# A change to a kernel

A Trainium2 kernel in raw Bass. Each change is traced through the code before it is run; then its result is given, and at the end why.

## The reference

~~~python
import numpy as np
import jax
import jax.numpy as jnp
def _softmax(x, axis=-1):
    return jax.nn.softmax(x, axis=axis)
def _gelu(x):
    return jax.nn.gelu(x, approximate=True)
def _silu(x):
    return jax.nn.silu(x)
def _sigmoid(x):
    return jax.nn.sigmoid(x)
def _layernorm(x, axis=-1, eps=1e-05):
    m = jnp.mean(x, axis=axis, keepdims=True)
    v = jnp.var(x, axis=axis, keepdims=True)
    return (x - m) / jnp.sqrt(v + eps)
def _scatter_add(tgt, idx, src, axis=0):
    return tgt.at[idx].add(src)
def _segment_sum(src, seg, n):
    return jax.ops.segment_sum(src, seg, n)
kernel_name = 'mk_adj_resnorm_d1_adj_r2_c579a3'
def setup_inputs(seed: int=0):
    np.random.seed(seed)
    _w = jnp.asarray
    def _rec_inputs():
        import jax
        import jax.numpy as jnp
        _gk = jax.random.key(seed)
        x = -0.0002928 + 1 * jax.random.normal(jax.random.fold_in(_gk, 1), (4096, 256), jnp.float32)
        _a = jax.random.bernoulli(jax.random.fold_in(_gk, 2), 0.00195312, (4096, 4096))
        _a = jnp.logical_or(_a, jnp.swapaxes(_a, -1, -2))
        _a = jnp.logical_or(_a, jnp.eye(4096, dtype=bool))
        _af = _a.astype(jnp.float32)
        _af = _af * jax.random.uniform(jax.random.fold_in(_gk, 3), (4096, 4096), jnp.float32, 0.05, 5.41998)
        adj = _af
        return (x, adj)
    x, adj = _rec_inputs()
    def _L0_gnn_setup():
        import jax, jax.numpy as jnp
        import numpy as np
        N = 4096
        D = 256
        EPS = 1e-12
        key = jax.random.key(seed)
        k1, k2 = jax.random.split(key)
        cur = jax.random.normal(k1, (N, D), dtype=jnp.float32)
        incidence_m = jax.random.normal(k2, (N, N), dtype=jnp.float32)
        return {'cur': cur, 'incidence_m': incidence_m}
    _L0_gnn_all = _L0_gnn_setup()
    _L0_gnn_in = {k: v for k, v in _L0_gnn_all.items() if k in ()}
    del _L0_gnn_all
    return {'x': x, 'adj': adj}
def reference(x, adj):
    import jax
    import jax.numpy as jnp
    def _L0_gnn_ref(cur, incidence_m):
        import jax, jax.numpy as jnp
        import numpy as np
        N = 4096
        D = 256
        EPS = 1e-12
        mask = incidence_m > 0
        head = jax.lax.stop_gradient(mask.astype(incidence_m.dtype))
        head = head / jnp.maximum(jnp.sqrt(jnp.sum(head * head, axis=-1, keepdims=True)), EPS)
        inc = incidence_m + head
        edge_fea = inc @ cur
        edge_degree = jnp.sum(inc, axis=-1, keepdims=True)
        return edge_fea / edge_degree
    x = _layernorm(x + _L0_gnn_ref(x, adj), axis=-1)
    return x
_drawn_inputs = setup_inputs
def setup_inputs(seed=0):
    import zlib
    import numpy as np
    out = dict(_drawn_inputs(seed))
    spreads = {}
    factors = {}
    for name, (base, spread) in spreads.items():
        noise = np.random.default_rng([zlib.crc32(name.encode()), seed]).standard_normal(out[name].shape)
        drawn = base * np.exp(spread * noise) if base else spread * noise
        out[name] = jnp.asarray(drawn.astype(out[name].dtype))
    for name, factor in factors.items():
        out[name] = (out[name] * factor).astype(out[name].dtype)
    return out
~~~

## The kernel

This version passes the check below. Lines that stand in the diff are not repeated here, as marked.

~~~python
import concourse.bass as bass
from concourse import mybir
from contextlib import ExitStack
def gnn_resnorm_kernel(nc: bass.Bass, x: bass.AP, adj: bass.AP, out: bass.AP):
    fp32 = mybir.dt.float32
    fp32r = mybir.dt.float32r
    bf16 = mybir.dt.bfloat16
    ALU = mybir.AluOpType
    ACT = mybir.ActivationFunctionType
    P = 128
    N, D = x.shape
    TILES = N // P
    SQ = 32
    G = P // SQ
    COLS = N // G
    B = COLS // SQ
    NATIVE = 6
    SPLIT = B - NATIVE
    EPS = 1e-5
    SIGN_SCALE = 2.0 ** 60
    SIGN_BIAS = -2.0 ** -90
    FOUR_DMAS = 16 * G
    PORT_ORDER = [0, 2, 1, 3]
    adj_v = adj.rearrange("(t q r) (g c) -> t g r q c", q=G, r=SQ, g=G)
    x_v = x.rearrange("(g b j) d -> g j b d", g=G, j=SQ)
    x_rows = x.rearrange("(t p) d -> t p d", p=P)
    out_rows = out.rearrange("(t p) d -> t p d", p=P)
    ctx = ExitStack()
    with ctx:
        def sb(name, shape, dt):
            return ctx.enter_context(nc.sbuf_tensor(name, shape, dt))
        def pb(name, shape, dt):
            return ctx.enter_context(nc.psum_tensor(name, shape, dt))
        def sem(name):
            return ctx.enter_context(nc.semaphore(name))
        raw = sb("raw", [P, 2, G, COLS], fp32)
        inc = sb("inc", [P, G, COLS], fp32)
        incT = sb("incT", [P, 2, B, G, SQ], fp32)
        x_split = sb("x_split", [P, SPLIT, 2, D], fp32r)
        x_native = sb("x_native", [P, NATIVE, D], fp32)
        inc_split0 = sb("inc_split0", [P, 2, SPLIT, G, SQ], fp32r)
        with nc.sbuf_tensor("x_stage", [P, SPLIT, D], fp32) as x_stage:
            pass
        inc_split1 = sb("inc_split1", [P, 2, SPLIT, G, SQ], fp32r)
        inc_split = [inc_split0, inc_split1]
        rows = sb("rows", [P, 7, D], fp32)
        xres = rows[:, 0:2, :]
        y_main = rows[:, 2, :]
        y = rows[:, 3:5, :]
        result = rows[:, 5:7, :]
        sign_out = sb("sign_out", [P, COLS], bf16)
        part_sums = sb("part_sums", [P, 2, 2, G], fp32)
        count = sb("count", [P, 2, G], fp32)
        norm = sb("norm", [P, 2, G], fp32)
        half = sb("half", [P, G], fp32)
        minus_half = sb("minus_half", [P, 1], fp32)
        sign_bias = sb("sign_bias", [P, 1], fp32)
        table_load = sb("table_load", [P, 1], fp32)
        quad_sum = sb("quad_sum", [P, P], fp32)
        own_quarter = sb("own_quarter", [P, G], fp32)
        deg_pick = sb("deg_pick", [P, G], fp32)
        deg = sb("deg", [P, 1], fp32)
        rdeg = sb("rdeg", [P, 1], fp32)
        stats = sb("stats", [P, 6], fp32)
        stats_seen = sb("stats_seen", [P, 1], fp32)
        mean_var = sb("mean_var", [P, 2, 2], fp32)
        var_eps = sb("var_eps", [P, 2], fp32)
        rstd = sb("rstd", [P, 2], fp32)
# ... lines 69 to 88 stand in the diff
        scaled_ready = sem("scaled_ready")
        inc_ready = sem("inc_ready")
        incT_ready = sem("incT_ready")
        hi_by_act = sem("hi_by_act")
        hi_by_pool = sem("hi_by_pool")
        lo_by_pool = sem("lo_by_pool")
        native_done = sem("native_done")
        hi_used = sem("hi_used")
        edge_ready = sem("edge_ready")
        dve_step = sem("dve_step")
        y_ready = sem("y_ready")
        var_ready = sem("var_ready")
        rstd_ready = sem("rstd_ready")
        result_ready = sem("result_ready")
        stored = [sem(f"stored{s}") for s in range(2)]
        block = ctx.enter_context(nc.Block())
# ... lines 105 to 112 stand in the diff
            return x_split[:, X_AT[c]:X_AT[c + 1], h, :]
        def x_staged(c):
            return x_stage[:, X_AT[c]:X_AT[c + 1], :]
        def hi_of(s, q):
            return inc_split[s][:, 0, :, q, :]
        def lo_of(s, q):
            return inc_split[s][:, 1, :, q, :]
        def steps_to(t):
            return 5 * t - FIRST_SPLIT if t >= FIRST_SPLIT else 4 * t
        def load_piece(eng, t, s, k, g):
            eng.dma_start(raw[SQ * g:SQ * (g + 1), s, k, :], adj_v[t, g, :, k, :]).then_inc(raw_in[s][k], 16)
        @block.sync
        def _(sp):
            def load_quarter(t, s, k, reuse):
                if reuse:
                    sp.wait_ge(inc_ready, G * t - 2 * G + k + 1)
                for g in PORT_ORDER:
                    load_piece(sp, t, s, k, g)
            def load_residual(t, s, reuse):
                if reuse:
                    sp.wait_ge(y_ready, t - 1)
                sp.dma_start(xres[:, s, :], x_rows[t]).then_inc(xres_in[s], 16)
            def store(t, s):
                sp.wait_ge(result_ready, t + 1)
                sp.dma_start(out_rows[t], result[:, s, :]).then_inc(stored[s], 16)
            for k in range(G):
                for g in (0, 1):
                    load_piece(sp, 0, 0, k, g)
            for g in PORT_ORDER:
                sp.dma_start(x_native[SQ * g:SQ * (g + 1), :, :], x_v[g, :, SPLIT:B, :]).then_inc(x_native_in, 16)
            for k in range(G):
                load_quarter(1, 1, k, False)
            for c in range(4):
                for g in PORT_ORDER:
                    sp.dma_start(x_stage[SQ * g:SQ * (g + 1), X_AT[c]:X_AT[c + 1], :],
                                 x_v[g, :, X_AT[c]:X_AT[c + 1], :]).then_inc(x_in[c], 16)
            for s in range(2):
                load_residual(s, s, False)
            for s in range(2):
                for k in range(G):
                    load_quarter(2 + s, s, k, True)
            with sp.Fori(2, PAIRS) as u:
                for s in range(2):
                    t = 2 * u + s
                    for k in range(G):
                        load_quarter(t, s, k, True)
                    store(t - 4, s)
                    load_residual(t - 2, s, True)
            for s in range(2):
                store(TILES - 4 + s, s)
                load_residual(TILES - 2 + s, s, True)
            for s in range(2):
                store(TILES - 2 + s, s)
            for s in range(2):
# ... lines 167 to 186 stand in the diff
                if reuse and not staged:
# ... lines 188 to 206 stand in the diff
                if signs1:
                    scale_quarter(t + 1, 1 - s, 0)
                if signs2:
# ... lines 210 to 244 stand in the diff
            tile(TILES - 1, 1, PAIRS - 1, signs1=False, signs2=False)
        @block.gpsimd
        def _(pool):
            nc.gpsimd.memset(quad_sum[:, :], 0.0).then_inc(const_step, 1)
            nc.gpsimd.memset(half[:, :], 0.5)
            nc.gpsimd.memset(minus_half[:, :], -0.5)
            nc.gpsimd.memset(sign_bias[:, :], SIGN_BIAS)
            nc.gpsimd.memset(own_quarter[:, :], 0.0).then_inc(const_step, 1)
            pool.wait_ge(const_step, 2)
            for g in range(G):
                v = quad_sum[:, :].rearrange("p (g j) -> p g j", g=G)
                nc.gpsimd.affine_select(out=v, in_=v, compare_op=ALU.not_equal, fill=0.5, base=-SQ * g,
                                        pattern=[[0, G], [-1, SQ]], channel_multiplier=1).then_inc(const_step, 1)
                pool.wait_ge(const_step, 3 + g)
            for g in range(G):
# ... lines 260 to 266 stand in the diff
                nc.gpsimd.tensor_tensor(rstd[:, s:s + 1], var_eps[:, s:s + 1], minus_half[:, :],
                                        ALU.pow).then_inc(rstd_ready, 1)
            def low_quarter(t, s, q, reuse=False, behind=None):
                if reuse:
                    pool.wait_ge(edge_ready, t - 1)
                if behind is not None:
                    pool.wait_ge(incT_ready, G * t + behind + 1)
                t_split = t - FIRST_SPLIT
                if q in ACT_HI:
                    pool.wait_ge(hi_by_act, len(ACT_HI) * t_split + ACT_HI.index(q) + 1)
                else:
                    pool.wait_ge(hi_by_pool, len(POOL_HI) * t_split + POOL_HI.index(q) + 1)
                nc.gpsimd.tensor_tensor(lo_of(s, q), incT[:, s, 0:SPLIT, q, :], hi_of(s, q).bitcast(fp32),
                                        ALU.subtract).then_inc(lo_by_pool, 1)
# ... lines 281 to 313 stand in the diff
            tile(TILES - 2, 0)
            tile(TILES - 1, 1, more=False)
            for s in range(2):
                rstd_of(TILES - 2 + s, s)
        @block.vector
        def _(dve):
            def split_x_lo(c):
# ... lines 321 to 339 stand in the diff
                                               accum_out=part_sums[:, s, 0, q:q + 1]).then_inc(inc_ready, 1)
            def transpose_quarter(t, s, q, slot_split=True, reuse_slot=True):
                if q == 0:
                    if slot_split:
                        dve.wait_ge(lo_by_pool, G * (t - FIRST_SPLIT) - G)
                    elif reuse_slot:
                        dve.wait_ge(edge_ready, t - 1)
                    if slot_split:
                        dve.wait_ge(native_done, t - 1 - FIRST_SPLIT)
                dve.wait_ge(inc_ready, G * t + q + 1)
                nc.vector.transpose(incT[:, s, :, q, :],
                                    inc[:, q, :].rearrange("p (b j) -> p b j", j=SQ)).then_inc(incT_ready, 1)
            def residual(t, s, u, native=False):
                def step(ins):
# ... lines 354 to 360 stand in the diff
                after(1)
                step(nc.vector.reciprocal(rdeg[:, :], deg[:, :]))
                yield
                dve.wait_ge(edge_ready, t + 1)
                dve.wait_ge(xres_in[s], 16 * (u + 1))
                after(2)
                if native:
                    nc.vector.scalar_tensor_tensor(y[:, s, :], edge[s][:, 0:D], rdeg[:, :], xres[:, s, :],
                                                   ALU.mult, ALU.add).then_inc(y_ready, 1)
                else:
                    step(nc.vector.scalar_tensor_tensor(y_main[:, :], edge[s][:, D:2 * D], rdeg[:, :], xres[:, s, :],
                                                        ALU.mult, ALU.add))
                    yield
                    after(3)
                    nc.vector.scalar_tensor_tensor(y[:, s, :], edge[s][:, 0:D], rdeg[:, :], y_main[:, :],
                                                   ALU.mult, ALU.add).then_inc(y_ready, 1)
                yield
                dve.wait_ge(y_ready, t + 1)
                step(nc.vector.bn_stats(stats[:, :], y[:, s, :]))
                yield
                after(4)
                nc.vector.tensor_copy(stats_seen[:, :], stats[:, 0:1])
                step(nc.vector.bn_aggr(mean_var[:, s, :], stats[:, :]))
                yield
                after(5)
                nc.vector.tensor_scalar(var_eps[:, s:s + 1], mean_var[:, s, 1:2], EPS, None,
                                        ALU.add).then_inc(var_ready, 1)
                yield
            def normalise(t, s, u, reuse):
                dve.wait_ge(rstd_ready, t + 1)
                if reuse:
                    dve.wait_ge(stored[s], 16 * u)
                nc.vector.tensor_scalar(result[:, s, :], y[:, s, :], mean_var[:, s, 0:1], rstd[:, s:s + 1],
                                        ALU.subtract, ALU.mult).then_inc(result_ready, 1)
            def tile(t, s, u, native=False, slot_split=True, norm_before=True, reuse_result=True, more=True):
                steps = residual(t - 2, s, u - 1, native)
                inc_quarter(t, s, 0)
                next(steps, None)
                if norm_before:
                    normalise(t - 3, 1 - s, u - 2 + s, reuse_result)
                inc_quarter(t, s, 1)
                next(steps, None)
                transpose_quarter(t, s, 0, slot_split)
                next(steps, None)
                inc_quarter(t, s, 2)
                next(steps, None)
                if more:
                    count_of(t + 1, 1 - s)
                transpose_quarter(t, s, 1, slot_split)
                next(steps, None)
                inc_quarter(t, s, 3)
                next(steps, None)
# ... lines 413 to 439 stand in the diff
                tile(2 * u, 0, u)
                tile(2 * u + 1, 1, u)
            tile(TILES - 2, 0, PAIRS - 1)
            tile(TILES - 1, 1, PAIRS - 1, more=False)
            normalise(TILES - 3, 1, PAIRS - 2, True)
            for s in range(2):
                for _ in residual(TILES - 2 + s, s, PAIRS - 1):
                    pass
# ... lines 448 to 471 stand in the diff
            def native_matmul(s, b, x_of_b, start, stop):
                return nc.tensor.matmul(edge[s][:, 0:D], incT[:, s, b, :, :].rearrange("p q j -> p (q j)"), x_of_b,
                                        start=start, stop=stop)
            def native_tile(t, s, middle):
                pe.wait_ge(incT_ready, G * t + G)
                if t == 0:
                    pe.wait_ge(x_native_in, FOUR_DMAS)
                for n in range(NATIVE):
                    if n in middle:
                        middle[n]()
                    native_matmul(s, SPLIT + n, x_native[:, n, :], n == 0, False)
                for b in range(SPLIT):
                    if t == 0 and b in X_AT:
                        pe.wait_ge(x_in[X_AT.index(b)], FOUR_DMAS)
                    if NATIVE + b in middle:
# ... lines 487 to 508 stand in the diff
                                                start=False, stop=False)
# ... lines 510 to 535 stand in the diff
    import concourse.bacc as _bacc
    from concourse import mybir as _mybir
    from concourse.bass_utils import run_bass_kernel_spmd as _run
    nc = _bacc.Bacc("TRN2", target_bir_lowering=False, num_devices=1)
    arrays, args = {}, []
    for name in _INS:
        a = _np.ascontiguousarray(inputs[name])
        arrays[f"in_{name}_dram"] = a
        args.append(nc.dram_tensor(f"in_{name}_dram", a.shape, _mybir.dt.from_np(a.dtype), kind="ExternalInput").ap())
    shape = inputs["x"].shape
    args.append(nc.dram_tensor("out_0_dram", shape, _mybir.dt.float32, kind="ExternalOutput").ap())
    gnn_resnorm_kernel(nc, *args)
    r = _run(nc, [arrays], core_ids=[0])
    return r.results[0]["out_0_dram"]
~~~

## The check

Each version is built for the chip and then run in the instruction-level simulator with its race detector on. The run must end, and the outputs must be finite and agree with the reference within bounds. A version can fail by a data race, a semaphore race, a deadlock, NaN or inf, wrong values, a read of memory that it has not written, or a refusal by the build. The simulator fills memory that was never written with NaN and refuses most reads of bytes that still belong to an earlier tile.

## Change 1, to the kernel above

~~~diff
--- before.py
+++ after.py
@@ -69,20 +69,21 @@
         scaled = [pb(f"scaled{i}", [P, COLS], fp32) for i in range(2)]
         edge = [pb(f"edge{i}", [P, 512], fp32) for i in range(2)]
         sums = [pb(f"sums{i}", [P, 512], fp32) for i in range(2)]
-        first_sums = [sums[0], sums[1], edge[0], edge[1]]
+        early_sums = [[sums[0], sums[1], edge[0], edge[1]], [sums[0], sums[1], edge[1], sums[0]],
+                      [sums[1]] * 4, [sums[0]] * 4]
+        early_read = [[0, 0, 0, 0], [1, 2, 4, 5], [8, 9, 10, 11], [8, 13, 14, 15]]
         raw_in = [[sem(f"raw_in{s}{k}") for k in range(G)] for s in range(2)]
         x_in = [sem(f"x_in{i}") for i in range(4)]
         x_native_in = sem("x_native_in")
         x_hi_by_act = sem("x_hi_by_act")
-        x_lo_by_pool = sem("x_lo_by_pool")
         x_lo_by_dve = sem("x_lo_by_dve")
         xres_in = [sem(f"xres_in{s}") for s in range(2)]
         consts_ready = sem("consts_ready")
         const_step = sem("const_step")
         signs_ready = sem("signs_ready")
-        first_summed = sem("first_summed")
-        first_count = sem("first_count")
-        first_norm = sem("first_norm")
+        early_summed = sem("early_summed")
+        early_count = sem("early_count")
+        early_norm = sem("early_norm")
         summed = sem("summed")
         count_ready = sem("count_ready")
         norm_ready = sem("norm_ready")
@@ -105,8 +106,8 @@
         PAIRS = TILES // 2
         FIRST_SPLIT = 2
         X_AT = [0, 7, 14, 20, SPLIT]
-        X_LO_POOL = [0, 1]
-        X_LO_DVE = [2, 3]
+        X_PIECES = len(X_AT) - 1
+        EARLY = 4
         ACT_HI = [0, 3]
         POOL_HI = [1, 2]
         def x_part(c, h):
@@ -167,20 +168,22 @@
                 sp.wait_ge(stored[s], 16 * PAIRS)
         @block.scalar
         def _(act):
-            def sign_quarter(t, s, u, q, first=False, reuse=True):
+            def sign_quarter(t, s, u, q, first=False, reuse=True, early_reuse=False):
                 act.wait_ge(raw_in[s][q], (u + 1) * FOUR_DMAS)
                 if not first:
                     act.wait_ge(signs_ready, G * t + q)
-                if q == 0 and reuse:
-                    act.wait_ge(summed, t - 2)
+                if early_reuse:
+                    act.wait_ge(early_summed, G * (t - 2) + q + 1)
+                elif q == 0 and reuse:
+                    act.wait_ge(summed, t - 3)
                 nc.scalar.activation(sign_out[:, :], raw[:, s, q, :], ACT.Sign, scale=SIGN_SCALE,
                                      bias=sign_bias[:, 0:1], accum_out=part_sums[:, s, 1, q:q + 1]).then_inc(signs_ready, 1)
-            def scale_quarter(t, s, q, first=False):
-                if first:
-                    act.wait_ge(first_norm, q + 1)
+            def scale_quarter(t, s, q, early=False):
+                if early:
+                    act.wait_ge(early_norm, G * t + q + 1)
                 elif q == 0:
-                    act.wait_ge(norm_ready, t)
-                if not first or q >= 2:
+                    act.wait_ge(norm_ready, t - EARLY + 1)
+                if G * t + q - 1 > 0 if early else True:
                     act.wait_ge(inc_ready, G * t + q - 1)
                 nc.scalar.mul(scaled[q % 2][:, :], raw[:, s, q, :], norm[:, s, q:q + 1]).then_inc(scaled_ready, 1)
             def round_quarter(t, s, q, reuse=True, staged=False):
@@ -188,19 +191,18 @@
                     act.wait_ge(hi_used, t - 1 - FIRST_SPLIT)
                 if staged:
                     act.wait_ge(edge_ready, t - 1)
-                    act.wait_ge(x_lo_by_pool, len(X_LO_POOL))
-                    act.wait_ge(x_lo_by_dve, len(X_LO_DVE))
+                    act.wait_ge(x_lo_by_dve, X_PIECES)
                 act.wait_ge(incT_ready, G * t + q + 1)
                 nc.scalar.copy(hi_of(s, q), incT[:, s, 0:SPLIT, q, :]).then_inc(hi_by_act, 1)
             def split_x_hi(c):
                 act.wait_ge(x_in[c], FOUR_DMAS)
                 nc.scalar.copy(x_part(c, 0), x_staged(c)).then_inc(x_hi_by_act, 1)
-            def tile(t, s, u, signs1=True, signs2=True, reuse=True, staged=False):
+            def tile(t, s, u, signs1=True, signs2=True, early_reuse=False):
                 scale_quarter(t, s, 2)
                 if signs1:
-                    sign_quarter(t + 1, 1 - s, u + s, 2)
-                    sign_quarter(t + 1, 1 - s, u + s, 3)
-                round_quarter(t, s, 0, reuse, staged)
+                    sign_quarter(t + 1, 1 - s, u + s, 2, early_reuse=early_reuse)
+                    sign_quarter(t + 1, 1 - s, u + s, 3, early_reuse=early_reuse)
+                round_quarter(t, s, 0)
                 scale_quarter(t, s, 3)
                 if signs2:
                     sign_quarter(t + 2, s, u + 1, 0)
@@ -210,35 +212,63 @@
                     sign_quarter(t + 2, s, u + 1, 1)
                 if signs1:
                     scale_quarter(t + 1, 1 - s, 1)
-                round_quarter(t, s, 3, reuse, staged)
+                round_quarter(t, s, 3)
             for k in range(G):
                 for g in (2, 3):
                     load_piece(act, 0, 0, k, g)
             act.wait_ge(consts_ready, 1)
             nc.scalar.activation(table_load[:, :], sign_bias[:, :], ACT.Sign)
-            sign_quarter(0, 0, 0, 0, first=True, reuse=False)
-            sign_quarter(0, 0, 0, 1, reuse=False)
-            scale_quarter(0, 0, 0, first=True)
-            sign_quarter(0, 0, 0, 2, reuse=False)
-            scale_quarter(0, 0, 1, first=True)
-            sign_quarter(0, 0, 0, 3, reuse=False)
-            scale_quarter(0, 0, 2, first=True)
-            scale_quarter(0, 0, 3, first=True)
+            def sign_early(t, q):
+                sign_quarter(t, t % 2, t // 2, q, first=(t == 0 and q == 0), early_reuse=(t >= 2), reuse=False)
+            def scale_early(t, q):
+                scale_quarter(t, t % 2, q, early=True)
+            sign_early(0, 0)
+            sign_early(0, 1)
+            scale_early(0, 0)
+            sign_early(0, 2)
+            scale_early(0, 1)
+            sign_early(0, 3)
+            scale_early(0, 2)
+            scale_early(0, 3)
+            sign_early(1, 0)
+            sign_early(1, 1)
+            scale_early(1, 0)
+            sign_early(1, 2)
+            scale_early(1, 1)
+            sign_early(1, 3)
+            scale_early(1, 2)
+            scale_early(1, 3)
+            for c in range(X_PIECES):
+                split_x_hi(c)
+            sign_early(2, 0)
+            sign_early(2, 1)
+            scale_early(2, 0)
+            sign_early(2, 2)
+            scale_early(2, 1)
+            round_quarter(2, 0, 0, reuse=False)
+            sign_early(2, 3)
+            scale_early(2, 2)
+            sign_early(3, 0)
+            scale_early(2, 3)
+            sign_early(3, 1)
+            scale_early(3, 0)
+            sign_early(3, 2)
+            round_quarter(2, 0, 3, reuse=False)
+            scale_early(3, 1)
+            sign_early(3, 3)
+            scale_early(3, 2)
+            round_quarter(3, 1, 0, staged=True)
+            scale_early(3, 3)
             for q in range(G):
-                sign_quarter(1, 1, 0, q, reuse=False)
-            for q in range(G):
-                scale_quarter(1, 1, q)
-            for c in range(4):
-                split_x_hi(c)
-            for q in range(G):
-                sign_quarter(2, 0, 1, q, reuse=False)
-            scale_quarter(2, 0, 0)
-            scale_quarter(2, 0, 1)
-            sign_quarter(3, 1, 1, 0)
-            sign_quarter(3, 1, 1, 1)
-            tile(2, 0, 1, reuse=False)
-            tile(3, 1, 1, staged=True)
-            with act.Fori(2, PAIRS - 1) as u:
+                sign_quarter(4, 0, 2, q, early_reuse=True)
+            round_quarter(3, 1, 3, staged=True)
+            sign_quarter(5, 1, 2, 0, early_reuse=True)
+            scale_quarter(4, 0, 0)
+            sign_quarter(5, 1, 2, 1, early_reuse=True)
+            scale_quarter(4, 0, 1)
+            tile(4, 0, 2, early_reuse=True)
+            tile(5, 1, 2)
+            with act.Fori(3, PAIRS - 1) as u:
                 tile(2 * u, 0, u)
                 tile(2 * u + 1, 1, u)
             tile(TILES - 2, 0, PAIRS - 1, signs2=False)
@@ -260,7 +290,7 @@
                 last = nc.gpsimd.memset(own_quarter[SQ * g:SQ * (g + 1), g:g + 1], 2.0)
             last.then_inc(consts_ready, 1)
             def norm_of(t, s):
-                pool.wait_ge(count_ready, t)
+                pool.wait_ge(count_ready, t - EARLY + 1)
                 nc.gpsimd.tensor_tensor(norm[:, s, :], count[:, s, :], half[:, :], ALU.pow).then_inc(norm_ready, 1)
             def rstd_of(t, s):
                 pool.wait_ge(var_ready, t + 1)
@@ -281,33 +311,43 @@
             def round_quarter(t, s, q):
                 nc.gpsimd.tensor_scalar(hi_of(s, q), incT[:, s, 0:SPLIT, q, :], 1.0, 1.0,
                                         ALU.mult, ALU.mult).then_inc(hi_by_pool, 1)
-            def split_x_lo(c):
-                pool.wait_ge(x_hi_by_act, c + 1)
-                nc.gpsimd.tensor_tensor(x_part(c, 1), x_staged(c), x_part(c, 0).bitcast(fp32),
-                                        ALU.subtract).then_inc(x_lo_by_pool, 1)
-            def tile(t, s, reuse=True, staged=False, more=True):
+            def norm_early(t, q):
+                pool.wait_ge(early_count, G * t + q + 1)
+                nc.gpsimd.tensor_tensor(norm[:, t % 2, q:q + 1], count[:, t % 2, q:q + 1], half[:, 0:1],
+                                        ALU.pow).then_inc(early_norm, 1)
+            def tile(t, s, more=True):
                 if more:
                     norm_of(t + 1, 1 - s)
-                if staged:
-                    pool.wait_ge(x_hi_by_act, len(X_AT) - 1)
-                    pool.wait_ge(x_lo_by_dve, len(X_LO_DVE))
-                low_quarter(t, s, 0, reuse, behind=1)
+                low_quarter(t, s, 0, True, behind=1)
                 round_quarter(t, s, 1)
                 rstd_of(t - 2, s)
                 low_quarter(t, s, 1, behind=2)
                 round_quarter(t, s, 2)
                 low_quarter(t, s, 2)
                 low_quarter(t, s, 3)
-            for q in range(G):
-                pool.wait_ge(first_count, q + 1)
-                nc.gpsimd.tensor_tensor(norm[:, 0, q:q + 1], count[:, 0, q:q + 1], half[:, 0:1],
-                                        ALU.pow).then_inc(first_norm, 1)
-            norm_of(1, 1)
-            for c in X_LO_POOL:
-                split_x_lo(c)
-            norm_of(2, 0)
-            tile(2, 0, reuse=False)
-            tile(3, 1, staged=True)
+            for t in range(3):
+                for q in range(G):
+                    norm_early(t, q)
+            low_quarter(2, 0, 0, behind=1)
+            round_quarter(2, 0, 1)
+            norm_early(3, 0)
+            low_quarter(2, 0, 1, behind=2)
+            round_quarter(2, 0, 2)
+            norm_early(3, 1)
+            low_quarter(2, 0, 2)
+            rstd_of(0, 0)
+            norm_early(3, 2)
+            low_quarter(2, 0, 3)
+            norm_early(3, 3)
+            pool.wait_ge(x_lo_by_dve, X_PIECES)
+            low_quarter(3, 1, 0, True, behind=1)
+            round_quarter(3, 1, 1)
+            norm_of(4, 0)
+            rstd_of(1, 1)
+            low_quarter(3, 1, 1, behind=2)
+            round_quarter(3, 1, 2)
+            low_quarter(3, 1, 2)
+            low_quarter(3, 1, 3)
             with pool.Fori(2, PAIRS - 1) as u:
                 tile(2 * u, 0)
                 tile(2 * u + 1, 1)
@@ -321,19 +361,19 @@
                 dve.wait_ge(x_hi_by_act, c + 1)
                 nc.vector.tensor_tensor(x_part(c, 1), x_staged(c), x_part(c, 0).bitcast(fp32),
                                         ALU.subtract).then_inc(x_lo_by_dve, 1)
-            def first_count_of(q):
-                dve.wait_ge(first_summed, q + 1)
-                nc.vector.tensor_scalar(count[:, 0, q:q + 1], first_sums[q][:, 0:1], float(N // 2), 1.0,
-                                        ALU.add, ALU.max).then_inc(first_count, 1)
+            def count_early(t, q):
+                dve.wait_ge(early_summed, G * t + q + 1)
+                nc.vector.tensor_scalar(count[:, t % 2, q:q + 1], early_sums[t][q][:, 2 * G + q:2 * G + q + 1],
+                                        float(N // 2), 1.0, ALU.add, ALU.max).then_inc(early_count, 1)
             def count_of(t, s):
-                dve.wait_ge(summed, t)
+                dve.wait_ge(summed, t - 1)
                 nc.vector.tensor_scalar(count[:, s, :], sums[s][:, G:2 * G], float(N // 2), 1.0,
                                         ALU.add, ALU.max).then_inc(count_ready, 1)
             def inc_quarter(t, s, q, reuse=True, reuse_deg=True):
                 if reuse:
                     dve.wait_ge(incT_ready, G * t - G + q + 1)
                 if reuse_deg and q == 0:
-                    dve.wait_ge(summed, t)
+                    dve.wait_ge(summed, t - 1)
                 dve.wait_ge(scaled_ready, G * t + q + 1)
                 nc.vector.scalar_tensor_tensor(inc[:, q, :], raw[:, s, q, :], 0.0, scaled[q % 2][:, :],
                                                ALU.is_gt, ALU.add,
@@ -354,7 +394,7 @@
                     ins.then_inc(dve_step, 1)
                 def after(k):
                     dve.wait_ge(dve_step, steps_to(t) + k - (1 if native and k > 2 else 0))
-                dve.wait_ge(summed, t + 2)
+                dve.wait_ge(summed, t + 1)
                 step(nc.vector.scalar_tensor_tensor(deg_pick[:, :], sums[s][:, 0:G], 1.0, own_quarter[:, :],
                                                     ALU.mult, ALU.mult, accum_out=deg[:, :]))
                 yield
@@ -413,27 +453,46 @@
                 transpose_quarter(t, s, 2, slot_split)
                 next(steps, None)
                 transpose_quarter(t, s, 3, slot_split)
-            first_count_of(0)
-            first_count_of(1)
+            def tile_early(t, s, native_before):
+                steps = residual(t - 2, s, t // 2 - 1, True) if native_before else iter(())
+                for q in range(G):
+                    count_early(t, q)
+                    inc_quarter(t, s, q, t > 0, native_before)
+                    if t == 3 and q == 0:
+                        normalise(0, 0, 0, False)
+                    next(steps, None)
+                    transpose_quarter(t, s, q, False, native_before)
+                    if q > 0:
+                        next(steps, None)
+            count_early(0, 0)
+            count_early(0, 1)
             inc_quarter(0, 0, 0, False, False)
-            first_count_of(2)
+            count_early(0, 2)
             transpose_quarter(0, 0, 0, False, False)
             inc_quarter(0, 0, 1, False, False)
-            first_count_of(3)
+            count_early(0, 3)
             transpose_quarter(0, 0, 1, False, False)
             inc_quarter(0, 0, 2, False, False)
             transpose_quarter(0, 0, 2, False, False)
+            count_early(1, 0)
             inc_quarter(0, 0, 3, False, False)
             transpose_quarter(0, 0, 3, False, False)
-            count_of(1, 1)
-            for q in range(G):
-                inc_quarter(1, 1, q, True, False)
-                transpose_quarter(1, 1, q, False, False)
-            for c in X_LO_DVE:
+            count_early(1, 1)
+            inc_quarter(1, 1, 0, True, False)
+            transpose_quarter(1, 1, 0, False, False)
+            count_early(1, 2)
+            inc_quarter(1, 1, 1, True, False)
+            transpose_quarter(1, 1, 1, False, False)
+            count_early(1, 3)
+            inc_quarter(1, 1, 2, True, False)
+            transpose_quarter(1, 1, 2, False, False)
+            inc_quarter(1, 1, 3, True, False)
+            transpose_quarter(1, 1, 3, False, False)
+            for c in range(X_PIECES):
                 split_x_lo(c)
-            count_of(2, 0)
-            tile(2, 0, 1, native=True, slot_split=False, norm_before=False)
-            tile(3, 1, 1, native=True, slot_split=False, reuse_result=False)
+            tile_early(2, 0, True)
+            tile_early(3, 1, True)
+            count_of(4, 0)
             tile(4, 0, 2, reuse_result=False)
             tile(5, 1, 2)
             with dve.Fori(3, PAIRS - 1) as u:
@@ -448,24 +507,28 @@
                 normalise(TILES - 2 + s, s, PAIRS - 1, True)
         @block.tensor
         def _(pe):
-            def sum_first(q):
-                pe.wait_ge(signs_ready, q + 1)
-                nc.tensor.matmul(first_sums[q][:, 0:1], quad_sum[:, :], part_sums[:, 0, 1, q:q + 1],
-                                 start=True, stop=True).then_inc(first_summed, 1)
-            def sum_signs(t, s):
-                pe.wait_ge(signs_ready, G * t + G)
-                nc.tensor.matmul(sums[s][:, G:2 * G], quad_sum[:, :], part_sums[:, s, 1, :],
+            def sum_early(t, q):
+                pe.wait_ge(signs_ready, G * t + q + 1)
+                if early_read[t][q]:
+                    pe.wait_ge(early_count, early_read[t][q])
+                if t == 3 and q == 0:
+                    pe.wait_ge(dve_step, steps_to(0) + 1)
+                nc.tensor.matmul(early_sums[t][q][:, 2 * G + q:2 * G + q + 1], quad_sum[:, :],
+                                 part_sums[:, t % 2, 1, q:q + 1], start=True, stop=True).then_inc(early_summed, 1)
+            def sum_degree(t, s):
+                pe.wait_ge(incT_ready, G * t + G)
+                pe.wait_ge(early_count, G * (t + 1) + G)
+                nc.tensor.matmul(sums[s][:, 0:G], quad_sum[:, :], part_sums[:, s, 0, :],
                                  start=True, stop=True).then_inc(summed, 1)
-            def sum_quadrants(t, s, reuse=True, signs=True, first=False):
+            def sum_quadrants(t, s, signs=True, early=False):
                 pe.wait_ge(incT_ready, G * t + G)
                 if signs:
                     pe.wait_ge(signs_ready, G * t + 3 * G)
-                if first:
-                    pe.wait_ge(first_count, G)
+                if early:
+                    pe.wait_ge(early_count, EARLY * G)
                 else:
-                    pe.wait_ge(count_ready, t)
-                if reuse:
-                    pe.wait_ge(dve_step, steps_to(t - 2) + 1)
+                    pe.wait_ge(count_ready, t - EARLY + 1)
+                pe.wait_ge(dve_step, steps_to(t - 2) + 1)
                 nc.tensor.matmul(sums[s][:, 0:2 * G], quad_sum[:, :],
                                  part_sums[:, s, :, :].rearrange("p k q -> p (k q)"),
                                  start=True, stop=True).then_inc(summed, 1)
@@ -487,22 +550,23 @@
                         middle[NATIVE + b]()
                     last = native_matmul(s, b, x_stage[:, b, :], False, b == SPLIT - 1)
                 return last
-            def native_products(t, s, signs):
+            def native_products(t, s, middle):
                 pe.wait_ge(incT_ready, G * t + G)
                 pe.wait_ge(y_ready, t - 1)
                 for n in range(NATIVE):
+                    if ("native", n) in middle:
+                        middle["native", n]()
                     last = native_matmul(s, SPLIT + n, x_native[:, n, :], n == 0, False)
-                    if n == SUMS_AT:
-                        sum_quadrants(t, s, signs=signs)
                 last.then_inc(native_done, 1)
-            def split_products(t, s, first):
+            def split_products(t, s, first, middle):
                 t_split = t - FIRST_SPLIT
                 pe.wait_ge(hi_by_act, len(ACT_HI) * (t_split + 1))
                 pe.wait_ge(hi_by_pool, len(POOL_HI) * (t_split + 1))
                 if first:
-                    pe.wait_ge(x_lo_by_pool, len(X_LO_POOL))
-                    pe.wait_ge(x_lo_by_dve, len(X_LO_DVE))
+                    pe.wait_ge(x_lo_by_dve, X_PIECES)
                 for b in range(SPLIT):
+                    if ("hi", b) in middle:
+                        middle["hi", b]()
                     for c0, c1 in ((0, D), (D, 2 * D)) if b == 0 else ((0, 2 * D),):
                         last = nc.tensor.matmul(edge[s][:, c0:c1], inc_split[s][:, 0, b, :, :].rearrange("p q j -> p (q j)"),
                                                 x_split[:, b, :, :].rearrange("p h d -> p (h d)")[:, c0:c1],
@@ -510,26 +574,35 @@
                 last.then_inc(hi_used, 1)
                 pe.wait_ge(lo_by_pool, G * t_split + G)
                 for b in range(SPLIT):
+                    if ("lo", b) in middle:
+                        middle["lo", b]()
                     last = nc.tensor.matmul(edge[s][:, D:2 * D], inc_split[s][:, 1, b, :, :].rearrange("p q j -> p (q j)"),
                                             x_split[:, b, 0, :], start=False, stop=(b == SPLIT - 1))
                 last.then_inc(edge_ready, 1)
-            SUMS_AT = 3
-            def tile(t, s, signs=True, first=False):
-                native_products(t, s, signs)
-                split_products(t, s, first)
+            def tile(t, s, middle, first=False):
+                native_products(t, s, middle)
+                split_products(t, s, first, middle)
+            SUMS_AT = ("native", 4)
             pe.wait_ge(consts_ready, 1)
             for q in range(G):
-                sum_first(q)
-            native_tile(0, 0, {3: lambda: sum_signs(1, 1)}).then_inc(edge_ready, 1)
-            native_tile(1, 1, {12: lambda: sum_quadrants(0, 0, reuse=False, first=True),
-                               26: lambda: sum_quadrants(1, 1, reuse=False)}).then_inc(edge_ready, 1)
-            tile(2, 0, first=True)
-            tile(3, 1)
+                sum_early(0, q)
+            sum_early(1, 0)
+            sum_early(1, 1)
+            native_tile(0, 0, {1: lambda: sum_early(1, 2), 6: lambda: sum_early(1, 3)}).then_inc(edge_ready, 1)
+            native_tile(1, 1, {2: lambda: sum_degree(0, 0), 6: lambda: sum_early(2, 0), 11: lambda: sum_early(2, 1),
+                               16: lambda: sum_early(2, 2), 20: lambda: sum_early(2, 3),
+                               23: lambda: sum_degree(1, 1), 26: lambda: sum_early(3, 0),
+                               30: lambda: sum_early(3, 1)}).then_inc(edge_ready, 1)
+            tile(2, 0, {("hi", 2): lambda: sum_early(3, 2), ("hi", 10): lambda: sum_early(3, 3),
+                        ("lo", 10): lambda: sum_quadrants(2, 0, early=True)}, first=True)
+            tile(3, 1, {("lo", 4): lambda: sum_quadrants(3, 1, early=True)})
             with pe.Fori(2, PAIRS - 1) as u:
                 for s in range(2):
-                    tile(2 * u + s, s)
-            tile(TILES - 2, 0, signs=False)
-            tile(TILES - 1, 1, signs=False)
+                    t = 2 * u + s
+                    tile(t, s, {SUMS_AT: lambda: sum_quadrants(t, s)})
+            for s in range(2):
+                t = TILES - 2 + s
+                tile(t, s, {SUMS_AT: lambda: sum_quadrants(t, s, signs=False)})
 _INS = ["x", "adj"]
 def kernel(**inputs):
     import numpy as _np
~~~

### Trace

1. The hunks in order.
- Allocation: `first_sums` becomes `early_sums`/`early_read`, over banks sums[0..1] and edge[0..1]. `x_lo_by_pool` goes, and the `first_*` semaphores become `early_*`.
- Constants: `EARLY = 4`, `X_PIECES = 4`.
- ACT: signs and scales for tiles 0 to 3 go per quarter. `summed` and `norm_ready` thresholds are rebased, and tiles 4 and 5 are peeled.
- Pool: `norm_of` is rebased. `norm_early` is woven into tile 2's work, tile 3 is written out, and the x low split leaves.
- DVE: `count_early` and `tile_early` arrive, and `summed` waits drop by one. All four x low pieces sit here, and `normalise(0, ...)` moves inside tile 3.
- PE: `sum_early`, `sum_degree`, rebased `sum_quadrants`, and dictionaries of interleaved calls.

2. Is a PSUM bank overwritten before its count is read?
- (1,0) goes to sums[0] behind early_count 1, and (1,1) to sums[1] behind 2.
- (1,2) goes to edge[1] behind 4, the count of (0,3).
- (1,3) goes to sums[0] behind 5, the count of (1,0).
- Tile 2 uses sums[1] behind 8, 9, 10, 11.
- Tile 3 uses sums[0] behind 8, 13, 14, 15, plus `dve_step` at least 1, the degree read of tile 0.
- `sum_degree(0,0)` waits for 8 and `sum_degree(1,1)` for 12.

Columns 8 to 11 stay inside the 512-column bank. Each reuse is closed by its own count.

3. Do the early sums disturb the accumulation in edge? The Trainium skill's PSUM page says a first matmul clears the written bits of the whole bank. `sum_early(1,2)` writes edge[1] while tile 0 accumulates in edge[0], so they are different banks. `native_tile(1)` writes edge[1] column 10 only after incT_ready 8. The DVE transpose behind that value needs scaled 7, early_norm 7 and early_count 7, which is the read of (1,2). Closed.

4. Does the staged region stay safe? `x_stage` shares bytes with `inc_split1`. ACT's `round_quarter(3, 1, 0, staged=True)` waits for edge_ready 2 and x_lo_by_dve 4. Pool waits for `x_lo_by_dve, X_PIECES`, and `low_quarter(3, 1, 0, True, behind=1)` waits for edge_ready 2. x_lo 4 follows x_hi 4, since each `split_x_lo` waits for its hi piece. The removed pool wait on `x_hi_by_act` is therefore covered.

5. Do the tile 0 and 1 interleavings progress?
- PE sums tile 0 and then (1,0) and (1,1) before `native_tile(0)`. These need signs 5 and 6 and early_count 1 and 2.
- DVE counts (1,0) before `inc_quarter(0,0,3)`.
- ACT scale (1,0) needs early_norm 5 and inc_ready 3, and both are reachable.
- ACT then signs (1,2), so PE's position 1 in `native_tile(0)` passes once incT_ready is 4.
- (1,3) needs early_count 5, already given.
- DVE finishes tile 1 with incT_ready 8, and then the x splits run.

No cycle here.

6. Tile 2. PE in `native_tile(1)` does `sum_degree(0,0)`, giving summed 1, then (2,0) at position 6. DVE `tile_early(2)` starts with count (2,0), giving early_count 9. It waits for summed 1 in `inc_quarter`, takes the degree step, and transposes behind edge_ready 1. Quarters 1 to 3 advance residual 0. Pool's `norm_early(2, q)` follows counts 9 to 12. ACT's `round_quarter(2, 0, 0, reuse=False)` needs incT_ready 9, present. DVE leaves tile 2 with early_count 12, inc_ready 12 and var_ready 1.

7. Tile 3, first quarter. PE passes position 23 with early_count 12, so summed is 2. At position 26 it needs signs 13 and dve_step 1, both available, so (3,0) is summed. DVE `count_early(3, 0)` raises early_count to 13. Pool, after `low_quarter(2,0,0)` and `round_quarter(2,0,1)`, runs `norm_early(3, 0)`. ACT then issues scale (3,0), scaled_ready is 13, and DVE `inc_quarter(3,1,0)` runs.

8. What does DVE meet next? The loop body reads:
`count_early(t, q)`, `inc_quarter(...)`, `if t == 3 and q == 0: normalise(0, 0, 0, False)`.
`normalise` begins with `dve.wait_ge(rstd_ready, t + 1)`, so DVE waits for rstd_ready 1. The only printed increment is in `rstd_of`, on Pool. Can Pool reach `rstd_of(0, 0)`?

9. Pool's order after `norm_early(3, 0)`:
- `low_quarter(2, 0, 1, behind=2)`: incT_ready 11 and hi_by_pool 1, both present.
- `round_quarter(2, 0, 2)`.
- `norm_early(3, 1)`: `pool.wait_ge(early_count, G * t + q + 1)` = 4*3 + 1 + 1 = 14.
- `low_quarter(2, 0, 2)`.
- `rstd_of(0, 0)`.

The wait for 14 stands before `rstd_of(0, 0)`. The counts of tiles 0, 1 and 2 give 12, and count (3,0) gives 13. The fourteenth is `count_early(3, 1)`, in DVE's iteration q=1, after the `normalise` of iteration q=0.

10. Could something else supply either value? `early_count` is incremented only in `count_early`, on DVE, and no earlier call adds an extra one: the prologue lists (0,0) to (0,3) and (1,0) to (1,3) once each, and `tile_early(2)` adds four. `rstd_of` runs nowhere before this point on Pool, since the loop over `norm_early` for t 0 to 2 contains no call to it. Each engine executes its stream in order, so neither wait can be bypassed. DVE waits for Pool's rstd_ready 1 and Pool waits for DVE's early_count 14. The cycle does not depend on timing.

11. Remaining places, briefly. `sum_quadrants(2,0)` waits for early_count 16 and `sum_quadrants(3,1)` for dve_step 5, both later than the cycle. Rebased thresholds agree: count_of(4) waits for summed 3, after two degree sums and `sum_quadrants(2,0)`. norm_of(4) waits for count_ready 1. The lambdas in the PE loops are called while t and s hold their own values. No new operand is illegal: Pool's `norm_early` uses only SBUF count, norm and half, and DVE reads one PSUM tensor per count.

12. Weighing: the bank and staging orders close. The cycle between DVE's `normalise(0, 0, 0, False)` and Pool's `norm_early(3, 1)` is certain on every schedule, and comes before any output is stored. The forecast is that the run stops there in deadlock.

Verdict before the run: it deadlocks (chance of passing: 3 in 100).

### Result

The version deadlocked.

~~~text
DeadlockException: Deadlock detected!
simulate(): machine quiescent with 33 timeline(s) still parked — deadlock:
  core 0 I-1068: parked on SemWait { wait: SyncWait { sync_type: semaphore, id: 138, ant_name: Some("rstd_ready"), wait_mode: sem_ge_imm, wait_value: Some(1), wait_reg: None }, receive_overhead_ns: 7 }
  core 0 I-1642: parked on SemWait { wait: SyncWait { sync_type: semaphore, id: 121, ant_name: Some("early_count"), wait_mode: sem_ge_imm, wait_value: Some(14), wait_reg: None }, receive_overhead_ns: 29 }
  core 0 I-2127: parked on SemWait { wait: SyncWait { sync_type: semaphore, id: 139, ant_name: Some("result_ready"), wait_mode: sem_ge_reg, wait_value: None, wait_reg: Some("SP_tmp_239") }, receive_overhead_ns: 0 }
[cut]
~~~

## Trying a fix

Steps 8 to 10 found it: the wait on rstd_ready 1 is DVE's normalise(0, 0, 0, False), and the wait on early_count 14 is Pool's norm_early(3, 1). Moving normalise behind inc_quarter(3, 1, 1) puts count_early(3, 1) first and leaves Pool's order alone.

~~~diff
--- before.py
+++ after.py
@@ -459,5 +459,5 @@
                     count_early(t, q)
                     inc_quarter(t, s, q, t > 0, native_before)
-                    if t == 3 and q == 0:
+                    if t == 3 and q == 1:
                         normalise(0, 0, 0, False)
                     next(steps, None)
~~~

Before normalise, DVE now raises early_count to 14, so Pool passes norm_early(3, 1). low_quarter(2, 0, 2) needs only hi_by_pool 2, and var_ready 1 dates from tile 2, so rstd_of(0, 0) follows. PE reaches sum_early(3, 1) with early_count 13. The result still precedes normalise(1, 1), and its inputs stay unchanged. The recounted waits up to tile 5 close; the remaining risk is a race that the deadlock hid. Chance of passing: 85 in 100.

The patched version passed the check.

The pass confirms that normalise behind `count_early(3, 1)` ends the deadlock, and shows no race behind it; the patched version was not run on a chip. It cures the order and gives up only the chance for tile 0's normalise to run before quarter 1 of tile 3. By the code, `rstd_of(0, 0)` ahead of `norm_early(3, 1)` would also do. The try took the reported wait on early_count 14 for Pool's, but the message names no engine: PE's `sum_early(3, 2)` waits for 14 too, as a follower of the cycle.

## Why change 1 failed

On in-order engines a wait must not stand ahead of an increment that its own producer needs first; the code's waits decide this. The passing kernel had the same normalise, but DVE made `count_of(3, 1)` for all four quarters during tile 2. The Trainium skill's page on debugging hangs lists unsatisfiable semaphore waits as a cause, so a chip would hang too (not run).

The trace in hindsight. The forecast of a deadlock was right; steps 8 to 10 decided it.

Step 1 is false in "`normalise(0, ...)` moves inside tile 3". The old `tile(3, 1, 1, ...)` already ran it after `inc_quarter(t, s, 0)`. What moved behind it were the counts (3, 1) to (3, 3); the count of (3, 0) still runs ahead of it.

The deadlock left the later `sum_quadrants` waits untested. The patched version ran through them and showed no bank or staging fault, which agrees with steps 2, 4 and 11.

To carry over. When one count is split into per-quarter counts and woven among other work on two in-order engines, check each wait against what its producer must pass first. Here that meant asking whether the engine that owes count 14 waits, before giving it, for something the other engine places after its own wait for 14.
